# Node in-degree counts moved from the vector engine's window compare to the tensor engine, with message sums and counts added in one pass over a joint SBUF tensor

A Trainium2 kernel in raw Bass, reviewed for correctness before it was run.

## The reference

~~~python
import numpy as np
import jax
import jax.numpy as jnp
def _softmax(x, axis=-1):
    return jax.nn.softmax(x, axis=axis)
def _gelu(x):
    return jax.nn.gelu(x, approximate=True)
def _silu(x):
    return jax.nn.silu(x)
def _sigmoid(x):
    return jax.nn.sigmoid(x)
def _layernorm(x, axis=-1, eps=1e-05):
    m = jnp.mean(x, axis=axis, keepdims=True)
    v = jnp.var(x, axis=axis, keepdims=True)
    return (x - m) / jnp.sqrt(v + eps)
def _scatter_add(tgt, idx, src, axis=0):
    return tgt.at[idx].add(src)
def _segment_sum(src, seg, n):
    return jax.ops.segment_sum(src, seg, n)
kernel_name = 'mk_gnn_preln_d1_gnn_r8_ce48a6'
def setup_inputs(seed: int=0):
    np.random.seed(seed)
    _w = jnp.asarray
    def _rec_inputs():
        import jax
        import jax.numpy as jnp
        _gk = jax.random.key(seed)
        x = -0.000202 + 1 * jax.random.normal(jax.random.fold_in(_gk, 1), (12500, 128), jnp.float32)
        src = jax.random.randint(jax.random.fold_in(_gk, 2), (400000,), 0, 12500, jnp.int32)
        dst = jax.random.randint(jax.random.fold_in(_gk, 3), (400000,), 0, 12500, jnp.int32)
        _o = jnp.argsort(dst, stable=True)
        src = src[_o]
        dst = dst[_o]
        edge_attr_32 = 0.000196303 + 1.00016 * jax.random.normal(jax.random.fold_in(_gk, 11), (400000, 32), jnp.float32)
        return (x, src, dst, edge_attr_32)
    x, src, dst, edge_attr_32 = _rec_inputs()
    def _L0_gnn_setup():
        import jax, jax.numpy as jnp
        import numpy as np
        N, E = (6250, 100000)
        ND, ED, OD = (128, 32, 128)
        key = jax.random.key(seed)
        ks = jax.random.split(key, 12)
        inp = {'x': jax.random.normal(ks[0], (N, ND), dtype=jnp.float32), 'ei': jax.random.randint(ks[1], (2, E), 0, N, dtype=jnp.int64), 'ea': jax.random.normal(ks[2], (E, ED), dtype=jnp.float32), 'w1': jax.random.normal(ks[3], (2 * ND + ED, OD), dtype=jnp.float32) / np.sqrt(2 * ND + ED), 'b1': jnp.zeros((OD,), dtype=jnp.float32), 'w2': jax.random.normal(ks[4], (OD, OD), dtype=jnp.float32) / np.sqrt(OD), 'b2': jnp.zeros((OD,), dtype=jnp.float32), 'w_ih': jax.random.normal(ks[5], (OD, 3 * ND), dtype=jnp.float32) / np.sqrt(OD), 'b_ih': jnp.zeros((3 * ND,), dtype=jnp.float32), 'w_hh': jax.random.normal(ks[6], (ND, 3 * ND), dtype=jnp.float32) / np.sqrt(ND), 'b_hh': jnp.zeros((3 * ND,), dtype=jnp.float32)}
        return inp
    _L0_gnn_all = _L0_gnn_setup()
    _L0_gnn_in = {k: v for k, v in _L0_gnn_all.items() if k in ('w1', 'b1', 'w2', 'b2', 'w_ih', 'b_ih', 'w_hh', 'b_hh')}
    del _L0_gnn_all
    return {'x': x, 'src': src, 'dst': dst, 'edge_attr_32': edge_attr_32, 'L0_gnn_w1': _L0_gnn_in['w1'], 'L0_gnn_b1': _L0_gnn_in['b1'], 'L0_gnn_w2': _L0_gnn_in['w2'], 'L0_gnn_b2': _L0_gnn_in['b2'], 'L0_gnn_w_ih': _L0_gnn_in['w_ih'], 'L0_gnn_b_ih': _L0_gnn_in['b_ih'], 'L0_gnn_w_hh': _L0_gnn_in['w_hh'], 'L0_gnn_b_hh': _L0_gnn_in['b_hh']}
def reference(x, src, dst, edge_attr_32, L0_gnn_w1, L0_gnn_b1, L0_gnn_w2, L0_gnn_b2, L0_gnn_w_ih, L0_gnn_b_ih, L0_gnn_w_hh, L0_gnn_b_hh):
    import jax
    import jax.numpy as jnp
    def _L0_gnn_ref(x, ei, ea, w1, b1, w2, b2, w_ih, b_ih, w_hh, b_hh):
        import jax, jax.numpy as jnp
        import numpy as np
        N, E = (6250, 100000)
        ND, ED, OD = (128, 32, 128)
        s, d = (ei[0], ei[1])
        h = jnp.concatenate([x[s], x[d], ea], axis=-1)
        m = jax.nn.relu(h @ w1 + b1) @ w2 + b2
        agg = jax.ops.segment_sum(m, d, num_segments=x.shape[0])
        gi = agg @ w_ih + b_ih
        gh = x @ w_hh + b_hh
        i_r, i_z, i_n = jnp.split(gi, 3, axis=-1)
        h_r, h_z, h_n = jnp.split(gh, 3, axis=-1)
        r = jax.nn.sigmoid(i_r + h_r)
        z = jax.nn.sigmoid(i_z + h_z)
        n = jnp.tanh(i_n + r * h_n)
        return (1.0 - z) * n + z * x
    edge_index = jnp.stack([src, dst])
    h = jnp.maximum(_layernorm(x, axis=-1), 0.0)
    x = x + _L0_gnn_ref(h, edge_index, edge_attr_32, L0_gnn_w1, L0_gnn_b1, L0_gnn_w2, L0_gnn_b2, L0_gnn_w_ih, L0_gnn_b_ih, L0_gnn_w_hh, L0_gnn_b_hh)
    return x
_drawn_inputs = setup_inputs
def setup_inputs(seed=0):
    import zlib
    import numpy as np
    out = dict(_drawn_inputs(seed))
    spreads = {'L0_gnn_b1': (0.0, 0.1),
     'L0_gnn_b2': (0.0, 0.1),
     'L0_gnn_b_ih': (0.0, 0.766),
     'L0_gnn_b_hh': (0.0, 0.8)}
    factors = {}
    for name, (base, spread) in spreads.items():
        noise = np.random.default_rng([zlib.crc32(name.encode()), seed]).standard_normal(out[name].shape)
        drawn = base * np.exp(spread * noise) if base else spread * noise
        out[name] = jnp.asarray(drawn.astype(out[name].dtype))
    for name, factor in factors.items():
        out[name] = (out[name] * factor).astype(out[name].dtype)
    return out
~~~

## The kernel before

This version passed the check below.

Parts that the change does not touch are left out, as marked.

~~~python
from contextlib import ExitStack
import concourse.bass as bass
from concourse import mybir
ALU = mybir.AluOpType
ACT = mybir.ActivationFunctionType
AX = mybir.AxisListType
F32 = mybir.dt.float32
I32 = mybir.dt.int32
U8 = mybir.dt.uint8
U16 = mybir.dt.uint16
P = 128
EPS = 1e-05
N = 12500
NT = -(-N // P)
NPAD = NT * P
NB = 7
LOADS_AHEAD = 4
N_ZERO_DVE = N // 3
POOL_FROM = 2
ACT_FROM = 6
BATCHES = NT // NB
TAIL = N - (NT - 1) * P
assert BATCHES % 2 == 0 and BATCHES * NB == NT
E = 400000
T = 5
G = 5
GE = T * P
GROUPS = E // GE
CHUNKS = GROUPS // G
TILES = GROUPS * T
assert CHUNKS * G * GE == E
ED = 32
WB = P - ED
W = WB - 1
BMAX = N - W
GW = P // 4
GBMAX = N - GW
GB = 8
FN = N // CHUNKS
assert FN * CHUNKS == N
LAG = 2
LN = LAG * FN
SETS = ((0, 1, 2), (3, 4))
NSETS = len(SETS)
SET_OF = {s: k for k, members in enumerate(SETS) for s in members}
STARTS = {members[0]: k for k, members in enumerate(SETS)}
ENDS = {members[-1]: k for k, members in enumerate(SETS)}
ONEHOT_PLACE = (0, 1, 2, 0, 1)
AHEAD = 3
PGAP = P + 4
PICKED = (2, 3, 4)
NPICKS = len(PICKED) * P
N_ACT = (40, 40, 40, 40, 40)
N_DVE = (40, 32, 40, 32, 40)
PER_TURN = tuple(a + d for a, d in zip(N_ACT, N_DVE))
FIRST = tuple(sum(PER_TURN[:k]) for k in range(G + 1))
ROOM = max(PER_TURN)
ABREAST = 16
# ... lines 59 to 65 left out
SCRATCH = 8192
HT_AT = SCRATCH + P
IN_RANGE = "src holds node indices, 0 to N - 1, and they are made into places in a row of hT"
assert HT_AT + 4 * N <= 2 ** 16
BASE_IN_RANGE = "a window's base is a least node index, and a minimum holds it so that the window ends with the nodes"
D = 128
GATES = 3 * D
ROW = D + 4
def sums_of(k):
    return len(SETS[k]) + 1
def gather_tiles(s):
    return T - 1 if s in PICKED else T
def gnn_kernel(nc, x, src_cols, dst_cols, dst_rows, src_tiles, dst_tiles, ea_t, w1, b1, w2, b2, w_ih, b_ih, w_hh, b_hh, out):
    p_rows = nc.dram_tensor("p_rows", [NPAD, D], F32, kind="Internal").ap()
    base_f_dram = nc.dram_tensor("base_f_dram", [CHUNKS, NSETS], F32, kind="Internal").ap()
    part_f_dram = nc.dram_tensor("part_f_dram", [CHUNKS, G], F32, kind="Internal").ap()
    part_i_dram = nc.dram_tensor("part_i_dram", [CHUNKS, GB], U16, kind="Internal").ap()
    base_i_dram = nc.dram_tensor("base_i_dram", [CHUNKS, NSETS], I32, kind="Internal").ap()
    q_rows = nc.dram_tensor("q_rows", [NPAD, D], F32, kind="Internal").ap()
    pick_dram = nc.dram_tensor("pick_dram", [CHUNKS, NPICKS], U16, kind="Internal").ap()
    sum_rows = nc.dram_tensor("sum_rows", [NPAD, ROW], F32, kind="Internal").ap()
    with ExitStack() as ctx:
        def sb(name, shape, dt=F32):
            return ctx.enter_context(nc.sbuf_tensor(name, shape, dt))
        def sem(name):
            return ctx.enter_context(nc.semaphore(name))
        def sems(name, n):
            return [sem(f"{name}{i}") for i in range(n)]
        hT = sb("hT", [P, NPAD])
        acc = sb("acc", [P, NPAD])
        xt = acc[:, :].rearrange("p (n f) -> p n f", f=D)
        low = sb("low", [P, NPAD])
        deg = low[0:1, :]
        SW = NB * D
        stage = [low[:, k * SW:(k + 1) * SW].rearrange("p (n f) -> p n f", f=D) for k in range(2)]
        at = 2 * SW
        dst_nat = low[0:CHUNKS, at:at + G * GE].bitcast(I32)
        at += G * GE
        w1_src = low[:, at:at + D]
        at += D
        w2_sb = low[:, at:at + D]
        at += D
        w2T = low[:, at:at + D]
        at += D
        wih_sb = low[:, at:at + GATES]
        at += GATES
        xn = [low[:, at + k * NB * D:at + (k + 1) * NB * D] for k in range(2)]
        at += 2 * NB * D
        hT_batch = [low[:, at + k * NB * D:at + (k + 1) * NB * D] for k in range(2)]
        at += 2 * NB * D
        base_i = low[ED:ED + 1, at:at + CHUNKS * NSETS].bitcast(I32)
        at += CHUNKS * NSETS
        part_i = low[ED:ED + 1, at:at + CHUNKS * GB // 2].bitcast(U16)
        at += CHUNKS * GB // 2
        assert at <= NPAD
        picks = low[2 * ED:2 * ED + 1, NPAD - G * ROOM // 2:NPAD].bitcast(U16)
        assert at <= NPAD - G * ROOM // 2
        dst_int = sb("dst_int", [P, G * T], I32)
        dst_rel = sb("dst_rel", [P, G * T])
        rows = sb("rows", [P, G, T, D])
        onehot = sb("onehot", [P, 1 + max(ONEHOT_PLACE), T, GW + GB])
        places = onehot[:, :, :, :].rearrange("p g t w -> p (g t w)")[0:CHUNKS, 0:NPICKS].bitcast(I32)
        short_places = onehot[:, :, :, :].rearrange("p g t w -> p (g t w)")[0:CHUNKS, NPICKS:NPICKS + NPICKS // 2].bitcast(U16)
        base_bc = sb("base_bc", [P, CHUNKS * NSETS])
        part_bc = sb("part_bc", [P, CHUNKS * G])
        lhs = sb("lhs", [P, G, T, PGAP])
        dst_row = sb("dst_row", [WB, G, GE], I32)
        node_at = sb("node_at", [P, CHUNKS * NSETS])
        iota_p = sb("iota_p", [P, 1])
        rhs = sb("rhs", [P, NSETS, D])
        h_win = sb("h_win", [P, W])
        w1_dst = sb("w1_dst", [P, D])
        w1_keep = sb("w1_keep", [P, D])
        picked = sb("picked", [P, NPICKS])
        picked_bytes, hT_bytes = picked[:, :].bitcast(U8), hT[:, :].bitcast(U8)
        idx = sb("idx", [P, G, T], I32)
        count = sb("count", [WB, G])
        set_count = sb("set_count", [WB, NSETS])
        ident = sb("ident", [P, P])
        iota_w = sb("iota_w", [P, W])
        w2ih = sb("w2ih", [P, GATES])
        whh_sb = sb("whh_sb", [P, GATES])
        b2_col = sb("b2_col", [P, 1])
        b2ih = sb("b2ih", [1, GATES])
        bih_col = sb("bih_col", [P, 3])
        bhh_col = sb("bhh_col", [P, 3])
        brz_col = sb("brz_col", [P, 2])
# ... lines 153 to 184 left out
        g_sum, g_new = (rows[:, k, 0:2, :].rearrange("p t f -> p (t f)")[:, 0:ROW] for k in (1, 2))
        g_bc, g_eq, g_dup = (rows[:, 3, k, :] for k in range(3))
        g_earlier = rows[:, 4, 0, :]
        g_zero = rows[:, 4, 1:3, :].rearrange("p t f -> p (t f)")[:, 0:ROW]
        g_b1, g_one = rhs[0:1, 0, :], lhs[0:1, 0, 0, 0:P]
        g_cols = sb("g_cols", [P, 4])
        g_dstf, g_count, g_isdup, g_outf = (g_cols[:, k:k + 1] for k in range(4))
        ps = ctx.enter_context(nc.psum_tensor("ps", [P, 4096], F32))
        pre_ps = [ps[:, 1024 + k * 1024:1024 + k * 1024 + GE] for k in range(2)]
        seg_ps = ps[:, 3072:3072 + G * GW]
        count_ps = ps[0:1, 3072 + G * GW:3072 + G * GW + W]
        g_dst_ps = ps[:, 0:P]
        gate_ps = ps[:, 3584:3584 + 4 * FN].rearrange("p (g n) -> p g n", g=4)
        back_ps = ps[0:FN, 3584:3584 + D]
        gate_ps1 = ps[0:1, 3584:3584 + P]
        q_ps = ps[0:W, 0:D]
        iota_ps = ps[:, 512:512 + W]
        last_ps = [ps[:, b * 512:b * 512 + LN] for b in (0, 1, 2, 4)]
        last_back = ps[0:FN, 3584:3584 + LAG * D].rearrange("p (k f) -> p k f", k=LAG)
        xT_ps = [ps[:, k * 1024:k * 1024 + NB * D] for k in range(2)]
# ... lines 205 to 215 left out
            "stats_done", "aggr_done", "std_ready", "rstd_done", "shift_ready"))
        scaled, xn_dve_ready, xn_pool_ready, xn_act_ready, xT_ready, hT_ready, hT_kept = (sems(n, 2) for n in (
            "scaled", "xn_dve_ready", "xn_pool_ready", "xn_act_ready", "xT_ready", "hT_ready", "hT_kept"))
        p_ready, p_copied, p_stored = (sems(n, 2) for n in ("p_ready", "p_copied", "p_stored"))
        dst_rel_ready, ones_set, acc_zeroed, deg_zeroed, iota_kept = (sem(n) for n in (
            "dst_rel_ready", "ones_set", "acc_zeroed", "deg_zeroed", "iota_kept"))
        idx_in, ea_in, dst_row_in, rows_in = (sems(n, G) for n in ("idx_in", "ea_in", "dst_row_in", "rows_in"))
        onehot_ready, lhs_ready, pre_ready = (sems(n, G) for n in ("onehot_ready", "lhs_ready", "pre_ready"))
        summed, message_ready, seg_ready = (sems(n, G) for n in ("summed", "message_ready", "seg_ready"))
        h_win_ready, q_ready, rhs_ready, acc_added, counted = (sems(n, NSETS) for n in (
            "h_win_ready", "q_ready", "rhs_ready", "acc_added", "counted"))
        gates_ready, rz_ready, n_pre_ready, cand_ready, upd_ready, back_ready, out_ready, x_fin_in, stored = (sem(n) for n in (
            "gates_ready", "rz_ready", "n_pre_ready", "cand_ready", "upd_ready", "back_ready", "out_ready", "x_fin_in", "stored"))
        fin_chain = sem("fin_chain")
        picked_dve, picked_act = (sem(n) for n in ("picked_dve", "picked_act"))
        pick_in = sems("pick_in", G)
        src_in, places_ready, places_stored = (sem(n) for n in ("src_in", "places_ready", "places_stored"))
        g_zeroed, g_mask_set, g_scattered, g_chain, g_b1_in = (sem(n) for n in ("g_zeroed", "g_mask_set", "g_scattered", "g_chain", "g_b1_in"))
        g_h_ready, g_q_ready, g_q_copied, g_q_stored = (sem(n) for n in ("g_h_ready", "g_q_ready", "g_q_copied", "g_q_stored"))
        g_src_in, g_dst_in = pick_in[3:5]
# ... lines 236 to 239 left out
        block = ctx.enter_context(nc.Block())
        def wait(eng, s, value):
            if not (isinstance(value, int) and value <= 0):
                eng.wait_ge(s, value)
# ... lines 244 to 276 left out
        def _(sp):
# ... lines 278 to 281 left out
            def store(i, par):
                sp.wait_ge(p_copied[par], i + 1)
                sp.dma_start(pv[:, bass.ds((i * 2 + par) * NB, NB), :], stage[par]).then_inc(p_stored[par], 16)
            def load_next(i, par):
# ... lines 286 to 305 left out
            xv = x[0:(NT - 1) * P, :].rearrange("(n p) f -> p n f", p=P)
            sp.dma_start(xt[:, k * NB:NT - 1, :], xv[:, k * NB:NT - 1, :]).then_inc(x_in[1], 16)
            store(i, 1)
            def load_indices(c, s):
                wait(sp, rows_in[s], c * (16 * gather_tiles(s)))
                sp.dma_start(idx[:, s, :], src_cols[bass.ds(c * (G * P) + s * P, P), :]).then_inc(idx_in[s], 16)
            for s in range(G):
                load_indices(0, s)
            part = G * GE // LOADS_AHEAD
            def load_ranges(k):
                sp.dma_start(dst_nat[:, k * part:(k + 1) * part], dst_rows[:, k * part:(k + 1) * part]).then_inc(dstn_in, 16)
            store(turns + 0, 0)
            load_ranges(0)
            load_ranges(1)
            store(turns + 0, 1)
            sp.dma_start(rhs[WB:P, :, :], w1[2 * D:2 * D + ED, :].unsqueeze(1).to_broadcast([ED, NSETS, D])).then_inc(weights_in, 16)
            sp.dma_start(rhs[W:WB, :, :], b1.unsqueeze(0).unsqueeze(0).to_broadcast([1, NSETS, D])).then_inc(weights_in, 16)
            store(turns + 1, 0)
            load_ranges(2)
# ... lines 325 to 340 left out
            def load_picks(c, s):
                wait(sp, picked_act, (c - 1) * G + s + 1)
                wait(sp, picked_dve, (c - 1) * G + s + 1)
                sp.dma_start(picks[:, s * ROOM:s * ROOM + PER_TURN[s]],
                             pick_dram[bass.ds(c, 1), FIRST[s]:FIRST[s + 1]]).then_inc(pick_in[s], 16)
            def load_destinations(c):
                wait(sp, dst_rel_ready, c)
                sp.dma_start(dst_int[:], dst_cols[:, bass.ds(c * (G * T), G * T)]).then_inc(dst_in, 16)
            def load_group(c, s):
                wait(sp, lhs_ready[s], c)
                sp.dma_start(dst_row[:, s, :], dst_rows[bass.ds(c, 1), s * GE:(s + 1) * GE].to_broadcast([WB, GE])).then_inc(dst_row_in[s], 16)
                wait(sp, pre_ready[s], c)
                sp.dma_start(lhs[WB:P, s, :, 0:P],
                             ea_t[:, bass.ds(c * (G * GE) + s * GE, GE)].rearrange("f (t p) -> f t p", t=T)).then_inc(ea_in[s], 16)
            def chunk(c):
                for s in range(G):
# ... lines 357 to 365 left out
            def fast():
# ... lines 367 to 373 left out
                for par in range(2):
                    sp.wait_ge(p_stored[par], BATCHES // 2 * 16)
                    sp.wait_ge(hT_kept[par], BATCHES // 2)
                sp.dma_start(deg[0:1, 0:N], acc[0:1, 0:N]).then_inc(deg_zeroed, 16)
                sp.wait_ge(ranges_ready, 1)
                sp.wait_ge(w2ih_copied, 2)
                over_chunks(sp, chunk)
            def general():
# ... lines 382 to 387 left out
                with sp.Fori(0, TILES) as t:
                    sp.wait_ge(g_scattered, t * 16 + 16)
                    sp.dma_start(g_src, src_tiles[bass.ds(t, 1), :].rearrange("o p -> p o")).then_inc(g_src_in, 16)
                    sp.dma_start(g_dst, dst_tiles[bass.ds(t, 1), :].rearrange("o p -> p o")).then_inc(g_dst_in, 16)
                    sp.dma_start(lhs[WB:P, 0, 0, 0:P], ea_t[:, bass.ds(t * P, P)]).then_inc(g_ea_in, 16)
                sp.wait_ge(g_scattered, TILES * 16 + 16)
                def load_sums(j):
                    wait(sp, g_sumsT_ready, j)
                    sp.dma_start(g_sum, sum_rows[bass.ds(j * P, P), :]).then_inc(g_sums_in, 16)
                load_sums(0)
                with sp.Fori(1, NT) as j:
                    load_sums(j)
            choose(sp, fast, general)
        @block.gpsimd
        def _(pool):
            nc.gpsimd.memset(ident[:], 0.0).then_inc(ident_zeroed, 1)
            nc.gpsimd.memset(xt[:, NT - 1, :], 0.0).then_inc(pad_zeroed, 1)
            nc.gpsimd.memset(zero_col[:], 0.0)
            nc.gpsimd.iota(iota_w[:], [[1, W]], base=0, channel_multiplier=0, allow_small_or_imprecise_dtypes=True)
            nc.gpsimd.iota(iota_p[:], [[1, 1]], base=0, channel_multiplier=1, allow_small_or_imprecise_dtypes=True)
            nc.gpsimd.iota(floor_c[:], [[1, 1]], base=-FN, channel_multiplier=FN, allow_small_or_imprecise_dtypes=True)
            pool.wait_ge(ident_zeroed, 1)
            nc.gpsimd.affine_select(out=ident[:], in_=ident[:], compare_op=ALU.not_equal, fill=1.0, base=0,
                                    pattern=[[-1, P]], channel_multiplier=1).then_inc(consts_ready, 1)
            def normalise(i, par, first):
                pool.wait_ge(shift_ready[par], i + 1)
                if not first:
                    pool.wait_ge(xT_ready[par], i)
# ... lines 416 to 418 left out
                scale, offset = (v[:, par, POOL_FROM:ACT_FROM].unsqueeze(2).to_broadcast([P, k, D]) for v in (rstd, shift))
                nc.gpsimd.tensor_tensor(y, xr, scale, ALU.mult).then_inc(scaled[par], 1)
                pool.wait_ge(scaled[par], i + 1)
                nc.gpsimd.tensor_tensor(y, y, offset, ALU.add).then_inc(xn_pool_ready[par], 1)
            for par in range(2):
                normalise(0, par, True)
# ... lines 425 to 427 left out
            for par in range(2):
                pool.wait_ge(p_stored[par], BATCHES // 2 * 16)
            arrived_reg = pool.alloc_register("indices_arrived")
            def chunk(c):
# ... lines 432 to 435 left out
                for s in range(G):
                    pool.wait_ge(p_stored[1], BATCHES // 2 * 16)
                    pool.wait_ge(idx_in[s], arrived)
                    wait(pool, seg_ready[s], c)
                    for t in range(gather_tiles(s)):
                        pool.indirect_dma_start(
# ... lines 442 to 444 left out
            def general():
                for s in range(G):
                    pool.wait_ge(rows_in[s], 16 * gather_tiles(s))
                nc.gpsimd.memset(g_zero, 0.0).then_inc(g_zeroed, 1)
                nc.gpsimd.memset(g_one, 1.0).then_inc(g_zeroed, 1)
                nc.gpsimd.memset(g_earlier, 1.0).then_inc(g_zeroed, 1)
                pool.wait_ge(g_zeroed, 3)
                nc.gpsimd.affine_select(out=g_earlier, in_=g_earlier, compare_op=ALU.is_gt, fill=0.0, base=0,
# ... lines 453 to 460 left out
                with pool.Fori(0, TILES) as t:
                    pool.reg_add(arrived, t * 16, 16)
                    pool.wait_ge(p_stored[1], BATCHES // 2 * 16)
                    pool.wait_ge(g_src_in, arrived)
                    pool.wait_ge(g_dst_in, arrived)
# ... lines 466 to 680 left out
        def _(dve):
# ... lines 682 to 759 left out
            nc.vector.tensor_scalar(viol[0:CHUNKS, 0:1], viol[0:CHUNKS, 0:1], float(GW - 1), None, ALU.subtract)
            dve.wait_ge(consts_ready, 1)
            link(nc.vector.tensor_tensor(viol[0:CHUNKS, 1:2], floor_c[0:CHUNKS, :], viol[0:CHUNKS, 1:2], ALU.subtract))
            nc.vector.tensor_tensor(viol[0:CHUNKS, 2:3], viol[0:CHUNKS, 0:1], viol[0:CHUNKS, 1:2], ALU.max).then_inc(viol_ready, 1)
            dve.wait_ge(src_in, 16)
            nc.vector.tensor_scalar(short_places, places, 4, HT_AT, ALU.mult, ALU.add).then_inc(places_ready, 1)
            for par in range(2):
                dve.wait_ge(xT_ready[par], BATCHES // 2)
            nc.vector.memset(acc[:, 0:N_ZERO_DVE], 0.0).then_inc(acc_zeroed, 1)
            dve.wait_ge(bias_in, 48)
            nc.vector.tensor_tensor(brz_col[:], bih_col[:, 0:2], bhh_col[:, 0:2], ALU.add)
            dve.wait_ge(base_bc_in, 32)
            dve.wait_ge(base_i_in, 32)
            nc.vector.tensor_scalar(node_at[:], base_bc[:], iota_p[:], None, ALU.add).then_inc(ones_set, 1)
            nc.vector.memset(lhs[2 * ED:WB, :, :, 0:P], 1.0).then_inc(ones_set, 1)
            dve.wait_ge(hT_kept[0], BATCHES // 2)
            nc.vector.tensor_copy(iota_ps, iota_w[:]).then_inc(iota_kept, 1)
            dve.wait_ge(ones_set, 2)
            dve.wait_ge(iota_kept, 1)
            def relative(c):
                dve.wait_ge(dst_in, c * 16 + 16)
                wait(dve, onehot_ready[G - 1], c)
                nc.vector.tensor_tensor(dst_rel[:].rearrange("p (g t) -> p g t", g=G), dst_int[:].rearrange("p (g t) -> p g t", g=G),
                                        part_bc[:, bass.ds(c * G, G)].unsqueeze(2).to_broadcast([P, G, T]),
                                        ALU.subtract).then_inc(dst_rel_ready, 1)
            def build_onehot(c, s):
                user = onehot_holder(c, s)
                if user:
                    dve.wait_ge(seg_ready[user[1]], user[0] + 1)
                dve.wait_ge(dst_rel_ready, c + 1)
                nc.vector.tensor_tensor(onehot[:, ONEHOT_PLACE[s], :, 0:GW],
                                        dst_rel[:, s * T:(s + 1) * T].unsqueeze(2).to_broadcast([P, T, GW]),
                                        iota_ps[:, 0:GW].unsqueeze(1).to_broadcast([P, T, GW]), ALU.is_equal).then_inc(onehot_ready[s], 1)
            def build_lhs(c, s):
                dve.wait_ge(dst_row_in[s], c * 16 + 16)
                wait(dve, pre_ready[s], c)
                wait(dve, counted[SET_OF[s]], c)
                nc.vector.tensor_scalar(lhs[0:W, s, :, 0:P], dst_row[0:W, s, :].rearrange("w (t p) -> w t p", t=T),
                                        node_at[0:W, bass.ds(c * NSETS + SET_OF[s], 1)], 0.0, ALU.is_equal, ALU.add,
                                        accum_out=count[0:W, s:s + 1]).then_inc(lhs_ready[s], 1)
            def sum_counts(c, k):
                members = SETS[k]
                for s in members:
                    dve.wait_ge(lhs_ready[s], c + 1)
                wait(dve, seg_ready[members[-1]], c)
                nc.vector.tensor_reduce(set_count[0:W, k:k + 1], count[0:W, members[0]:members[-1] + 1], AX.X, ALU.add).then_inc(counted[k], 1)
            def wait_picks(c, s):
                dve.wait_ge(pick_in[s], c * 16 + 16)
                for slot in slots_in(s):
                    wait(dve, pre_ready[PICKED[slot]], c)
            def load_picks(s, part):
                at = s * ROOM + N_ACT[s]
                _, found = nc.values_load_multi_w_load_instructions(
                    picks[0:1, at + part[0]:at + part[1]], (mybir.EngineType.DVE,),
                    min_val=HT_AT, max_val=HT_AT + 4 * (N - 1), skip_runtime_bounds_check_because=IN_RANGE)
                return found
            def pick_columns(s, part, found):
                for k, place in enumerate(found, FIRST[s] + N_ACT[s] + part[0]):
                    last = nc.vector.tensor_copy(picked_bytes[:, 4 * k:4 * k + 4], hT_bytes[:, bass.ds(place - HT_AT, 4)])
                if part[1] == N_DVE[s]:
                    last.then_inc(picked_dve, 1)
            def add_pre(c, s):
                k = gather_tiles(s)
                dve.wait_ge(pre_ready[s], c + 1)
                dve.wait_ge(rows_in[s], c * (16 * k) + 16 * k)
                r = rows[:, s, 0:k, :].rearrange("p t f -> p (t f)")
                nc.vector.tensor_tensor(r, r, pre_ps[s % 2][:, 0:k * D], ALU.add).then_inc(summed[s], 1)
            def load_bases(c):
                _, parts = nc.values_load_multi_w_load_instructions(
                    part_i[0:1, bass.ds(c * GB, GB)], (mybir.EngineType.DVE,), min_val=0, max_val=GBMAX,
                    skip_runtime_bounds_check_because=BASE_IN_RANGE)
                _, bases = nc.values_load_multi_w_load_instructions(
                    base_i[0:1, bass.ds(c * NSETS, NSETS)], (mybir.EngineType.DVE,), min_val=0, max_val=BMAX,
                    skip_runtime_bounds_check_because=BASE_IN_RANGE)
                return parts, bases
            def add_segments(c, k, found):
                parts, bases = found
                dve.wait_ge(seg_ready[SETS[k][-1]], c + 1)
                old = set_before(c, k)
                if old:
                    dve.wait_ge(acc_added[old[1]], (old[0] + 1) * sums_of(old[1]))
                for at, s in enumerate(SETS[k]):
                    if at:
                        dve.wait_ge(acc_added[k], c * sums_of(k) + at)
                    part = acc[:, bass.ds(parts[s], GW)]
                    nc.vector.tensor_tensor(part, part, seg_ps[:, s * GW:(s + 1) * GW], ALU.add).then_inc(acc_added[k], 1)
                row = deg[0:1, bass.ds(bases[k], W)]
                nc.vector.tensor_tensor(row, row, count_ps, ALU.add).then_inc(acc_added[k], 1)
            def candidate_pre(n):
                dve.wait_ge(rz_ready, n + 1)
                nc.vector.scalar_tensor_tensor(out=upd[:], in0=gate_ps[:, 3, :], scalar=bhh_col[:, 2:3], in1=rz[:, 0, :],
                                               op0=ALU.add, op1=ALU.mult).then_inc(fin_chain, 1)
                dve.wait_ge(fin_chain, n * 3 + 1)
                nc.vector.tensor_tensor(cand[:], upd[:], gate_ps[:, 2, :], ALU.add).then_inc(n_pre_ready, 1)
            def update(n):
                dve.wait_ge(cand_ready, n + 1)
                h = hT[:, bass.ds(n * FN, FN)]
# ... lines 857 to 859 left out
                dve.wait_ge(fin_chain, n * 3 + 3)
                nc.vector.tensor_tensor(upd[:], upd[:], cand[:], ALU.add).then_inc(upd_ready, 1)
            def residual(n):
                dve.wait_ge(back_ready, n + 1)
                dve.wait_ge(x_fin_in, n * 16 + 16)
                wait(dve, stored, n * 16)
                nc.vector.tensor_tensor(out_fin[:], x_fin[:], back_ps, ALU.add).then_inc(out_ready, 1)
            def step(c, s, bases):
                n, ending = finishing(c)
# ... lines 869 to 871 left out
                        dve.wait_ge(deg_zeroed, 16)
                    add_segments(done[0], ENDS[done[1]], bases)
                old = before(c, s, 2)
                parts, found = parts_of(N_DVE[s]), []
                wait_picks(c, s)
                if s == 1 and old:
                    add_pre(*old)
                    found.append(load_picks(s, parts[0]))
                build_lhs(c, s)
                if s in ENDS:
                    sum_counts(c, ENDS[s])
                found.append(load_picks(s, parts[len(found)]))
                if s != 1 and old:
                    add_pre(*old)
                    found.append(load_picks(s, parts[1]))
                if old:
                    build_onehot(*old)
                for part in parts[len(found):]:
                    found.append(load_picks(s, part))
                for part, places_found in zip(parts, found):
# ... lines 892 to 910 left out
            def finish_last():
                n = CHUNKS - LAG
                dve.wait_ge(rz_ready, n + 1)
                nc.vector.scalar_tensor_tensor(out=last_upd, in0=last_ps[3], scalar=bhh_col[:, 2:3], in1=last_rz[:, 0, :],
                                               op0=ALU.add, op1=ALU.mult).then_inc(fin_chain, 1)
                dve.wait_ge(fin_chain, n * 3 + 1)
                nc.vector.tensor_tensor(last_cand, last_upd, last_ps[2], ALU.add).then_inc(n_pre_ready, 1)
                dve.wait_ge(cand_ready, n + 1)
                nc.vector.tensor_tensor(last_upd, hT[:, N - LN:N], last_cand, ALU.subtract).then_inc(fin_chain, 1)
# ... lines 920 to 922 left out
                dve.wait_ge(fin_chain, n * 3 + 3)
                nc.vector.tensor_tensor(last_upd, last_upd, last_cand, ALU.add).then_inc(upd_ready, 1)
                dve.wait_ge(x_fin_in, n * 16 + 16)
                dve.wait_ge(back_ready, n + 1)
                nc.vector.tensor_tensor(last_out, last_x, last_back, ALU.add).then_inc(out_ready, 1)
            def fast():
                dve.wait_ge(places_stored, 16)
# ... lines 930 to 976 left out
            link(nc.vector.tensor_reduce(flag_f[:], violT_ps, AX.X, ALU.max))
            nc.vector.tensor_scalar(flag_i[:], flag_f[:], 0.0, None, ALU.is_gt).then_inc(flag_ready, 1)
            choose(dve, fast, general)
        @block.tensor
        def _(pe):
            pe.wait_ge(consts_ready, 1)
            pe.wait_ge(w1_in, 16)
            def transpose_rows(i, par, first):
# ... lines 985 to 992 left out
            def products(i, par, first):
                pe.wait_ge(hT_ready[par], i + 1)
                if not first:
                    pe.wait_ge(p_copied[par], i)
                for t in range(NB):
                    last = nc.tensor.matmul(p_ps[par][:, t * D:(t + 1) * D], hT_batch[par][:, t * D:(t + 1) * D], w1_src,
# ... lines 999 to 1014 left out
            for par in range(2):
                pe.wait_ge(hT_kept[par], BATCHES // 2)
                pe.wait_ge(p_copied[par], BATCHES // 2)
            pe.wait_ge(weights_in, 16 * 7)
            nc.tensor.transpose(setup_ps[:, 0:D], w2_sb, ident[:]).then_inc(w2T_ready, 1)
            pe.wait_ge(w2T_copied, 1)
            nc.tensor.matmul(setup_ps[:, 0:GATES], w2T, wih_sb, start=True, stop=True).then_inc(w2ih_ready, 1)
            pe.wait_ge(w2ih_copied, 1)
            pe.wait_ge(bias_in, 48)
            nc.tensor.matmul(setup_ps[0:1, 0:GATES], b2_col[:], wih_sb, start=True, stop=True).then_inc(w2ih_ready, 1)
            pe.wait_ge(w2ih_copied, 2)
            pe.wait_ge(viol_ready, 1)
            nc.tensor.transpose(violT_ps, viol[0:CHUNKS, 2:3], ident[0:CHUNKS, 0:CHUNKS]).then_inc(violT_ready, 1)
            def window_product(c, k):
                old = set_before(c, k)
                if old:
                    pe.wait_ge(rhs_ready[old[1]], old[0] + 1)
                pe.wait_ge(h_win_ready[k], c + 1)
                nc.tensor.matmul(q_ps, h_win[:], w1_dst[:], start=True, stop=True).then_inc(q_ready[k], 1)
            def pre_activation(c, s):
                old = before(c, s, {0: 1, 1: 3}.get(s, 2))
# ... lines 1036 to 1038 left out
                pe.wait_ge(rhs_ready[k], c + 1)
                pe.wait_ge(lhs_ready[s], c + 1)
                pe.wait_ge(ea_in[s], c * 16 + 16)
                for t in range(T):
# ... lines 1043 to 1053 left out
                last.then_inc(pre_ready[s], 1)
            def segment_sums(c, s):
                k = SET_OF[s]
                pe.wait_ge(onehot_ready[s], c + 1)
                pe.wait_ge(message_ready[s], c * 2 + 2 if s in PICKED else c + 1)
                old = set_before(c, k)
                if s in STARTS and old:
                    pe.wait_ge(acc_added[old[1]], (old[0] + 1) * sums_of(old[1]))
                for t in range(T):
                    done = nc.tensor.matmul(seg_ps[:, s * GW:(s + 1) * GW], rows[:, s, t, :], onehot[:, ONEHOT_PLACE[s], t, 0:GW],
                                            start=(t == 0), stop=(t == T - 1))
                if s in ENDS:
                    pe.wait_ge(counted[k], c + 1)
                    done = nc.tensor.transpose(count_ps, set_count[0:W, k:k + 1], ident[0:W, 0:W])
                done.then_inc(seg_ready[s], 1)
            def gates(n):
                if not (isinstance(n, int) and n == 0):
                    wait(pe, out_ready, n)
                a, d, h = (v[:, bass.ds(n * FN, FN)] for v in (acc, deg, hT))
                for g in range(3):
                    cols = slice(g * D, (g + 1) * D)
                    nc.tensor.matmul(gate_ps[:, g, :], w2ih[:, cols], a, start=True, stop=False)
                    last = nc.tensor.matmul(gate_ps[:, g, :], b2ih[0:1, cols], d, start=False, stop=(g == 2))
                    if g < 2:
                        nc.tensor.matmul(gate_ps[:, g, :], whh_sb[:, cols], h, start=False, stop=True)
                nc.tensor.matmul(gate_ps[:, 3, :], whh_sb[:, 2 * D:3 * D], h, start=True, stop=True).then_inc(gates_ready, 1)
            def back(n):
                pe.wait_ge(upd_ready, n + 1)
                nc.tensor.transpose(back_ps, upd[:], ident[:]).then_inc(back_ready, 1)
            def step(c, s):
                n, ending = finishing(c)
# ... lines 1085 to 1096 left out
                if s == 4 and n is not None:
                    pe.wait_ge(acc_added[NSETS - 1], c * sums_of(NSETS - 1))
                    gates(n)
            def chunk(c):
# ... lines 1101 to 1105 left out
            def fast():
# ... lines 1107 to 1112 left out
                back(CHUNKS - LAG - 1)
                pe.wait_ge(rhs_ready[NSETS - 1], CHUNKS)
                pe.wait_ge(summed[G - 2], CHUNKS)
                pe.wait_ge(summed[G - 1], CHUNKS)
# ... lines 1117 to 1121 left out
                segment_sums(c, G - 1)
                pe.wait_ge(acc_added[NSETS - 1], CHUNKS * sums_of(NSETS - 1))
                a, d = acc[:, N - LN:N], deg[0:1, N - LN:N]
                for g in (2, 0, 1):
# ... lines 1126 to 1136 left out
            def general():
                pe.wait_ge(g_zeroed, 3)
                pe.wait_ge(g_b1_in, 16)
                def q_tile(j):
                    pe.wait_ge(g_h_ready, j + 1)
                    wait(pe, g_q_copied, j)
                    nc.tensor.matmul(seg_ps[:, 0:D], g_bc, w1_dst[:], start=True, stop=False)
                    nc.tensor.matmul(seg_ps[:, 0:D], g_one, g_b1, start=False, stop=True).then_inc(g_q_ready, 1)
                q_tile(0)
                with pe.Fori(1, NT) as j:
                    q_tile(j)
                with pe.Fori(0, TILES) as t:
                    pe.wait_ge(g_bc_ready, t + 1)
                    nc.tensor.transpose(g_dst_ps, g_bc, ident[:]).then_inc(g_bcT_ready, 1)
                    pe.wait_ge(g_ea_in, t * 16 + 16)
                    nc.tensor.matmul(pre_ps[0][:, 0:D], lhs[WB:P, 0, 0, 0:P], rhs[WB:P, 0, :], start=True,
                                     stop=True).then_inc(g_pre_ready, 1)
                    pe.wait_ge(g_message_ready, t + 1)
                    nc.tensor.matmul(seg_ps[:, 0:D], g_eq, g_p, start=True, stop=True).then_inc(g_seg_ready, 1)
                def transpose_sums(j):
                    pe.wait_ge(g_sums_in, j * 16 + 16)
# ... lines 1158 to 1166 left out
_OUTS = [((N, D), "float32")]
def kernel(**inputs):
# ... lines 1169 to 1189 left out
    for name, a in laid.items():
        arrays[f"in_{name}_dram"] = a
        args.append(nc.dram_tensor(f"in_{name}_dram", a.shape, _mybir.dt.from_np(a.dtype), kind="ExternalInput").ap())
    for i, (shape, dtype) in enumerate(_OUTS):
        dt = _mybir.dt.from_np(_np.dtype(dtype))
        args.append(nc.dram_tensor(f"out_{i}_dram", shape, dt, kind="ExternalOutput").ap())
# ... lines 1196 to 1199 left out
~~~

## The change

The number of edges per destination node is no longer accumulated while the window one-hot `lhs` is built. For each group, the tensor engine instead multiplies a column of ones by the one-hot it already uses for the segment sums. `acc` and `low` become two planes of one tensor `sums`, so a single vector add per group takes both the message sums and the counts out of PSUM. The small index tables leave `low`, and the rest of that plane and of the PSUM region is initialised so that the full-height add reads defined data.

~~~diff
--- before.py
+++ after.py
@@ -71,9 +71,9 @@
 D = 128
 GATES = 3 * D
 ROW = D + 4
 def sums_of(k):
-    return len(SETS[k]) + 1
+    return len(SETS[k])
 def gather_tiles(s):
     return T - 1 if s in PICKED else T
 def gnn_kernel(nc, x, src_cols, dst_cols, dst_rows, src_tiles, dst_tiles, ea_t, w1, b1, w2, b2, w_ih, b_ih, w_hh, b_hh, out):
     p_rows = nc.dram_tensor("p_rows", [NPAD, D], F32, kind="Internal").ap()
@@ -91,11 +91,11 @@
             return ctx.enter_context(nc.semaphore(name))
         def sems(name, n):
             return [sem(f"{name}{i}") for i in range(n)]
         hT = sb("hT", [P, NPAD])
-        acc = sb("acc", [P, NPAD])
+        sums = sb("sums", [P, 2, NPAD])
+        acc, low = sums[:, 0, :], sums[:, 1, :]
         xt = acc[:, :].rearrange("p (n f) -> p n f", f=D)
-        low = sb("low", [P, NPAD])
         deg = low[0:1, :]
         SW = NB * D
         stage = [low[:, k * SW:(k + 1) * SW].rearrange("p (n f) -> p n f", f=D) for k in range(2)]
         at = 2 * SW
@@ -112,15 +112,13 @@
         xn = [low[:, at + k * NB * D:at + (k + 1) * NB * D] for k in range(2)]
         at += 2 * NB * D
         hT_batch = [low[:, at + k * NB * D:at + (k + 1) * NB * D] for k in range(2)]
         at += 2 * NB * D
-        base_i = low[ED:ED + 1, at:at + CHUNKS * NSETS].bitcast(I32)
-        at += CHUNKS * NSETS
-        part_i = low[ED:ED + 1, at:at + CHUNKS * GB // 2].bitcast(U16)
-        at += CHUNKS * GB // 2
         assert at <= NPAD
-        picks = low[2 * ED:2 * ED + 1, NPAD - G * ROOM // 2:NPAD].bitcast(U16)
-        assert at <= NPAD - G * ROOM // 2
+        low_end = at
+        base_i = sb("base_i", [1, CHUNKS * NSETS], I32)[:, :]
+        part_i = sb("part_i", [1, CHUNKS * GB], U16)[:, :]
+        picks = sb("picks", [1, G * ROOM], U16)[:, :]
         dst_int = sb("dst_int", [P, G * T], I32)
         dst_rel = sb("dst_rel", [P, G * T])
         rows = sb("rows", [P, G, T, D])
         onehot = sb("onehot", [P, 1 + max(ONEHOT_PLACE), T, GW + GB])
@@ -138,10 +136,9 @@
         w1_keep = sb("w1_keep", [P, D])
         picked = sb("picked", [P, NPICKS])
         picked_bytes, hT_bytes = picked[:, :].bitcast(U8), hT[:, :].bitcast(U8)
         idx = sb("idx", [P, G, T], I32)
-        count = sb("count", [WB, G])
-        set_count = sb("set_count", [WB, NSETS])
+        ones_col = sb("ones_col", [P, 1])
         ident = sb("ident", [P, P])
         iota_w = sb("iota_w", [P, W])
         w2ih = sb("w2ih", [P, GATES])
         whh_sb = sb("whh_sb", [P, GATES])
@@ -190,10 +187,10 @@
         g_cols = sb("g_cols", [P, 4])
         g_dstf, g_count, g_isdup, g_outf = (g_cols[:, k:k + 1] for k in range(4))
         ps = ctx.enter_context(nc.psum_tensor("ps", [P, 4096], F32))
         pre_ps = [ps[:, 1024 + k * 1024:1024 + k * 1024 + GE] for k in range(2)]
-        seg_ps = ps[:, 3072:3072 + G * GW]
-        count_ps = ps[0:1, 3072 + G * GW:3072 + G * GW + W]
+        seg_ps = ps[:, 3072:3072 + G * 2 * GW]
+        group_ps = seg_ps.rearrange("p (g k n) -> p g k n", g=G, k=2)
         g_dst_ps = ps[:, 0:P]
         gate_ps = ps[:, 3584:3584 + 4 * FN].rearrange("p (g n) -> p g n", g=4)
         back_ps = ps[0:FN, 3584:3584 + D]
         gate_ps1 = ps[0:1, 3584:3584 + P]
@@ -221,10 +218,10 @@
             "dst_rel_ready", "ones_set", "acc_zeroed", "deg_zeroed", "iota_kept"))
         idx_in, ea_in, dst_row_in, rows_in = (sems(n, G) for n in ("idx_in", "ea_in", "dst_row_in", "rows_in"))
         onehot_ready, lhs_ready, pre_ready = (sems(n, G) for n in ("onehot_ready", "lhs_ready", "pre_ready"))
         summed, message_ready, seg_ready = (sems(n, G) for n in ("summed", "message_ready", "seg_ready"))
-        h_win_ready, q_ready, rhs_ready, acc_added, counted = (sems(n, NSETS) for n in (
-            "h_win_ready", "q_ready", "rhs_ready", "acc_added", "counted"))
+        h_win_ready, q_ready, rhs_ready, acc_added = (sems(n, NSETS) for n in (
+            "h_win_ready", "q_ready", "rhs_ready", "acc_added"))
         gates_ready, rz_ready, n_pre_ready, cand_ready, upd_ready, back_ready, out_ready, x_fin_in, stored = (sem(n) for n in (
             "gates_ready", "rz_ready", "n_pre_ready", "cand_ready", "upd_ready", "back_ready", "out_ready", "x_fin_in", "stored"))
         fin_chain = sem("fin_chain")
         picked_dve, picked_act = (sem(n) for n in ("picked_dve", "picked_act"))
@@ -311,8 +308,9 @@
                 sp.dma_start(idx[:, s, :], src_cols[bass.ds(c * (G * P) + s * P, P), :]).then_inc(idx_in[s], 16)
             for s in range(G):
                 load_indices(0, s)
             part = G * GE // LOADS_AHEAD
+            sp.wait_ge(consts_ready, 1)
             def load_ranges(k):
                 sp.dma_start(dst_nat[:, k * part:(k + 1) * part], dst_rows[:, k * part:(k + 1) * part]).then_inc(dstn_in, 16)
             store(turns + 0, 0)
             load_ranges(0)
@@ -402,8 +400,11 @@
         def _(pool):
             nc.gpsimd.memset(ident[:], 0.0).then_inc(ident_zeroed, 1)
             nc.gpsimd.memset(xt[:, NT - 1, :], 0.0).then_inc(pad_zeroed, 1)
             nc.gpsimd.memset(zero_col[:], 0.0)
+            nc.gpsimd.memset(ones_col[:], 1.0)
+            nc.gpsimd.memset(low[:, 2 * SW:2 * SW + G * GE], 0.0)
+            nc.gpsimd.memset(low[:, low_end:NPAD], 0.0)
             nc.gpsimd.iota(iota_w[:], [[1, W]], base=0, channel_multiplier=0, allow_small_or_imprecise_dtypes=True)
             nc.gpsimd.iota(iota_p[:], [[1, 1]], base=0, channel_multiplier=1, allow_small_or_imprecise_dtypes=True)
             nc.gpsimd.iota(floor_c[:], [[1, 1]], base=-FN, channel_multiplier=FN, allow_small_or_imprecise_dtypes=True)
             pool.wait_ge(ident_zeroed, 1)
@@ -771,12 +772,14 @@
             dve.wait_ge(base_bc_in, 32)
             dve.wait_ge(base_i_in, 32)
             nc.vector.tensor_scalar(node_at[:], base_bc[:], iota_p[:], None, ALU.add).then_inc(ones_set, 1)
             nc.vector.memset(lhs[2 * ED:WB, :, :, 0:P], 1.0).then_inc(ones_set, 1)
+            dve.wait_ge(p_copied[1], BATCHES // 2)
+            nc.vector.memset(seg_ps, 0.0).then_inc(iota_kept, 1)
             dve.wait_ge(hT_kept[0], BATCHES // 2)
             nc.vector.tensor_copy(iota_ps, iota_w[:]).then_inc(iota_kept, 1)
             dve.wait_ge(ones_set, 2)
-            dve.wait_ge(iota_kept, 1)
+            dve.wait_ge(iota_kept, 2)
             def relative(c):
                 dve.wait_ge(dst_in, c * 16 + 16)
                 wait(dve, onehot_ready[G - 1], c)
                 nc.vector.tensor_tensor(dst_rel[:].rearrange("p (g t) -> p g t", g=G), dst_int[:].rearrange("p (g t) -> p g t", g=G),
@@ -792,18 +795,10 @@
                                         iota_ps[:, 0:GW].unsqueeze(1).to_broadcast([P, T, GW]), ALU.is_equal).then_inc(onehot_ready[s], 1)
             def build_lhs(c, s):
                 dve.wait_ge(dst_row_in[s], c * 16 + 16)
                 wait(dve, pre_ready[s], c)
-                wait(dve, counted[SET_OF[s]], c)
                 nc.vector.tensor_scalar(lhs[0:W, s, :, 0:P], dst_row[0:W, s, :].rearrange("w (t p) -> w t p", t=T),
-                                        node_at[0:W, bass.ds(c * NSETS + SET_OF[s], 1)], 0.0, ALU.is_equal, ALU.add,
-                                        accum_out=count[0:W, s:s + 1]).then_inc(lhs_ready[s], 1)
-            def sum_counts(c, k):
-                members = SETS[k]
-                for s in members:
-                    dve.wait_ge(lhs_ready[s], c + 1)
-                wait(dve, seg_ready[members[-1]], c)
-                nc.vector.tensor_reduce(set_count[0:W, k:k + 1], count[0:W, members[0]:members[-1] + 1], AX.X, ALU.add).then_inc(counted[k], 1)
+                                        node_at[0:W, bass.ds(c * NSETS + SET_OF[s], 1)], None, ALU.is_equal).then_inc(lhs_ready[s], 1)
             def wait_picks(c, s):
                 dve.wait_ge(pick_in[s], c * 16 + 16)
                 for slot in slots_in(s):
                     wait(dve, pre_ready[PICKED[slot]], c)
@@ -827,25 +822,19 @@
             def load_bases(c):
                 _, parts = nc.values_load_multi_w_load_instructions(
                     part_i[0:1, bass.ds(c * GB, GB)], (mybir.EngineType.DVE,), min_val=0, max_val=GBMAX,
                     skip_runtime_bounds_check_because=BASE_IN_RANGE)
-                _, bases = nc.values_load_multi_w_load_instructions(
-                    base_i[0:1, bass.ds(c * NSETS, NSETS)], (mybir.EngineType.DVE,), min_val=0, max_val=BMAX,
-                    skip_runtime_bounds_check_because=BASE_IN_RANGE)
-                return parts, bases
-            def add_segments(c, k, found):
-                parts, bases = found
+                return parts
+            def add_segments(c, k, parts):
                 dve.wait_ge(seg_ready[SETS[k][-1]], c + 1)
                 old = set_before(c, k)
                 if old:
                     dve.wait_ge(acc_added[old[1]], (old[0] + 1) * sums_of(old[1]))
                 for at, s in enumerate(SETS[k]):
                     if at:
                         dve.wait_ge(acc_added[k], c * sums_of(k) + at)
-                    part = acc[:, bass.ds(parts[s], GW)]
-                    nc.vector.tensor_tensor(part, part, seg_ps[:, s * GW:(s + 1) * GW], ALU.add).then_inc(acc_added[k], 1)
-                row = deg[0:1, bass.ds(bases[k], W)]
-                nc.vector.tensor_tensor(row, row, count_ps, ALU.add).then_inc(acc_added[k], 1)
+                    part = sums[:, :, bass.ds(parts[s], GW)]
+                    nc.vector.tensor_tensor(part, part, group_ps[:, s, :, :], ALU.add).then_inc(acc_added[k], 1)
             def candidate_pre(n):
                 dve.wait_ge(rz_ready, n + 1)
                 nc.vector.scalar_tensor_tensor(out=upd[:], in0=gate_ps[:, 3, :], scalar=bhh_col[:, 2:3], in1=rz[:, 0, :],
                                                op0=ALU.add, op1=ALU.mult).then_inc(fin_chain, 1)
@@ -877,10 +866,8 @@
                 if s == 1 and old:
                     add_pre(*old)
                     found.append(load_picks(s, parts[0]))
                 build_lhs(c, s)
-                if s in ENDS:
-                    sum_counts(c, ENDS[s])
                 found.append(load_picks(s, parts[len(found)]))
                 if s != 1 and old:
                     add_pre(*old)
                     found.append(load_picks(s, parts[1]))
@@ -1059,13 +1046,13 @@
                 old = set_before(c, k)
                 if s in STARTS and old:
                     pe.wait_ge(acc_added[old[1]], (old[0] + 1) * sums_of(old[1]))
                 for t in range(T):
-                    done = nc.tensor.matmul(seg_ps[:, s * GW:(s + 1) * GW], rows[:, s, t, :], onehot[:, ONEHOT_PLACE[s], t, 0:GW],
+                    nc.tensor.matmul(group_ps[:, s, 0, :], rows[:, s, t, :], onehot[:, ONEHOT_PLACE[s], t, 0:GW],
+                                     start=(t == 0), stop=(t == T - 1))
+                for t in range(T):
+                    done = nc.tensor.matmul(group_ps[0:1, s, 1, :], ones_col[:], onehot[:, ONEHOT_PLACE[s], t, 0:GW],
                                             start=(t == 0), stop=(t == T - 1))
-                if s in ENDS:
-                    pe.wait_ge(counted[k], c + 1)
-                    done = nc.tensor.transpose(count_ps, set_count[0:W, k:k + 1], ident[0:W, 0:W])
                 done.then_inc(seg_ready[s], 1)
             def gates(n):
                 if not (isinstance(n, int) and n == 0):
                     wait(pe, out_ready, n)
~~~

## The check

The check is the build for the chip, then a run in the instruction-level simulator with its race detector on. The run must end, and the outputs must be finite and agree with the reference within bounds. The ways it can end:

A. it passes
B. a data race: two accesses to the same memory (SBUF, PSUM or DRAM) that nothing orders, a PSUM bank conflict among them
C. a semaphore race: a wait that different increments can meet, or an increment or clear that is not ordered with a wait and can change what the wait sees
D. deadlock or hang: instructions wait on each other for ever, whether the build finds the cycle, the simulator stops, or the run times out
E. NaN or inf turns up in an output or on the way
F. wrong values: finite, but they differ from the reference by more than the check allows
G. a read of memory that was never written or still holds another tile's data, or an access out of bounds
H. the build refuses the kernel: no space, an operand or instruction that the hardware rules do not allow, or a check of the builder such as low-precision accumulation
I. the chip stops the program with an error

## The review, before the run

**PSUM bank 6.** `seg_ps` is now `ps[:, 3072:3392]`, which is 320 fp32 columns inside one 512-column bank. `group_ps` gives each group 32 sum columns and 32 count columns. Every group uses `start=True`, which clears the bank's written-bits. The five sum matmuls finish before the five count matmuls begin, and groups run in order, so no group is open when another clears the bits; data stays.

The add reads all 128 partitions of the count half, while the matmul writes only partition 0. The rest comes from `nc.vector.memset(seg_ps, 0.0)`, so those rows add zero.

DVE reads after `seg_ready[SETS[k][-1]]`. PE starts the next set only after `acc_added[old[1]]` reaches its full count, so PE and DVE do not meet in this bank.

**Setup memset.** It waits for `p_copied[1]` to reach 7, which fits the second projection buffer lying in banks 6 and 7. `iota_kept` then counts two increments and DVE waits for 2. PE's first segment matmul follows `onehot_ready`, which comes later. The positions of `setup_ps` and `violT_ps` are not shown. PE may be writing them at this moment, and either one in bank 6 would be a race. This place deserves the least trust.

**Semaphore counts.** `sums_of` is 3 and 2, matching one increment per group. The waits `c * sums_of(k) + at`, `(old[0] + 1) * sums_of(old[1])` and `CHUNKS * sums_of(NSETS - 1)` use the same function. `counted` disappears with its increments and every shown wait. `seg_ready` still rises once per group, now on the last count matmul. It therefore still covers reuse of `rows` and `onehot`.

**Initialisation of `low`.** The add now touches all partitions.
- Columns 0:1792 (stage) are fully written by the projection copies.
- Columns 1792:4992 are `dst_nat`, loaded only on 125 partitions; Pool zeroes all 128 first.
- Columns 4992:9344 (weights, `xn`, `hT_batch`) have full height.
- Columns 9344:12544 are zeroed by Pool.

Integer patterns read as fp32 are tiny finite values. Only partition 0 is used as `deg`.

**Order on `low`.** The zeroing of `dst_nat` precedes its loads through `sp.wait_ge(consts_ready, 1)`. Pool reaches that increment without needing SP, so no cycle forms. Old readers of `low` all include partition 0, so they already had to finish before the `deg` DMA; the first add waits for `deg_zeroed`. `base_i`, `part_i` and `picks`, which stay live in the loop, were moved out.

**Adds against gates.** `gates(n)` reads columns below (c-1)*100 while chunk c adds at or above them, as enforced by `floor_c`. The two-plane operand has step 12544, so exact footprints stay disjoint. A detector using bounding ranges would see an overlap.

**`ones_col`.** It is written by Pool before the instruction that raises `consts_ready`, on which PE waits. `zero_col` and `iota_w` already rely on the same order.

**Shapes.** `sums[:, :, bass.ds(parts[s], GW)]` and `group_ps[:, s, :, :]` are both [128, 2, 32]. Step 12544 fits 16 bits. The count matmul has a [128, 1] stationary operand and a [1, 32] output, the form already used with `b2_col`. The new `tensor_scalar` call has the same form as the one for `node_at`.

**Values.** The range check allows a group at most 32 nodes, so the one-hot counts every edge exactly once. Zeros and ones sum exactly in fp32.

**Space.** The change adds 1000 + 2000 + 800 bytes per partition and drops about 24 net. The tensors shown come to about 210 KB and the hidden ones perhaps 4 KB more. If `SCRATCH = 8192` is the DMA scratch, about 221 KB is available and this fits. With 16 KiB of scratch, it would be very close.

Chances: A 77%, B 8%, C 2%, D 2%, E 1%, F 2%, G 2%, H 5%, I 1%.

Forecast: A.

## The result

The version passed the check.

## An earlier try

An earlier version of this change read memory that it had not written, or went out of bounds:

~~~text
RuntimeError: Attempt to read data for sbuf tensor sums (id: 7) accessed memory that's partially uninitialized
~~~

From that version to this one:

~~~diff
--- before.py
+++ after.py
@@ -108,18 +108,19 @@
         w2T = low[:, at:at + D]
         at += D
         wih_sb = low[:, at:at + GATES]
         at += GATES
         xn = [low[:, at + k * NB * D:at + (k + 1) * NB * D] for k in range(2)]
         at += 2 * NB * D
         hT_batch = [low[:, at + k * NB * D:at + (k + 1) * NB * D] for k in range(2)]
         at += 2 * NB * D
         assert at <= NPAD
+        low_end = at
         base_i = sb("base_i", [1, CHUNKS * NSETS], I32)[:, :]
         part_i = sb("part_i", [1, CHUNKS * GB], U16)[:, :]
         picks = sb("picks", [1, G * ROOM], U16)[:, :]
         dst_int = sb("dst_int", [P, G * T], I32)
         dst_rel = sb("dst_rel", [P, G * T])
         rows = sb("rows", [P, G, T, D])
         onehot = sb("onehot", [P, 1 + max(ONEHOT_PLACE), T, GW + GB])
         places = onehot[:, :, :, :].rearrange("p g t w -> p (g t w)")[0:CHUNKS, 0:NPICKS].bitcast(I32)
         short_places = onehot[:, :, :, :].rearrange("p g t w -> p (g t w)")[0:CHUNKS, NPICKS:NPICKS + NPICKS // 2].bitcast(U16)
@@ -302,18 +303,19 @@
             xv = x[0:(NT - 1) * P, :].rearrange("(n p) f -> p n f", p=P)
             sp.dma_start(xt[:, k * NB:NT - 1, :], xv[:, k * NB:NT - 1, :]).then_inc(x_in[1], 16)
             store(i, 1)
             def load_indices(c, s):
                 wait(sp, rows_in[s], c * (16 * gather_tiles(s)))
                 sp.dma_start(idx[:, s, :], src_cols[bass.ds(c * (G * P) + s * P, P), :]).then_inc(idx_in[s], 16)
             for s in range(G):
                 load_indices(0, s)
             part = G * GE // LOADS_AHEAD
+            sp.wait_ge(consts_ready, 1)
             def load_ranges(k):
                 sp.dma_start(dst_nat[:, k * part:(k + 1) * part], dst_rows[:, k * part:(k + 1) * part]).then_inc(dstn_in, 16)
             store(turns + 0, 0)
             load_ranges(0)
             load_ranges(1)
             store(turns + 0, 1)
             sp.dma_start(rhs[WB:P, :, :], w1[2 * D:2 * D + ED, :].unsqueeze(1).to_broadcast([ED, NSETS, D])).then_inc(weights_in, 16)
             sp.dma_start(rhs[W:WB, :, :], b1.unsqueeze(0).unsqueeze(0).to_broadcast([1, NSETS, D])).then_inc(weights_in, 16)
             store(turns + 1, 0)
@@ -394,18 +396,20 @@
                 with sp.Fori(1, NT) as j:
                     load_sums(j)
             choose(sp, fast, general)
         @block.gpsimd
         def _(pool):
             nc.gpsimd.memset(ident[:], 0.0).then_inc(ident_zeroed, 1)
             nc.gpsimd.memset(xt[:, NT - 1, :], 0.0).then_inc(pad_zeroed, 1)
             nc.gpsimd.memset(zero_col[:], 0.0)
             nc.gpsimd.memset(ones_col[:], 1.0)
+            nc.gpsimd.memset(low[:, 2 * SW:2 * SW + G * GE], 0.0)
+            nc.gpsimd.memset(low[:, low_end:NPAD], 0.0)
             nc.gpsimd.iota(iota_w[:], [[1, W]], base=0, channel_multiplier=0, allow_small_or_imprecise_dtypes=True)
             nc.gpsimd.iota(iota_p[:], [[1, 1]], base=0, channel_multiplier=1, allow_small_or_imprecise_dtypes=True)
             nc.gpsimd.iota(floor_c[:], [[1, 1]], base=-FN, channel_multiplier=FN, allow_small_or_imprecise_dtypes=True)
             pool.wait_ge(ident_zeroed, 1)
             nc.gpsimd.affine_select(out=ident[:], in_=ident[:], compare_op=ALU.not_equal, fill=1.0, base=0,
                                     pattern=[[-1, P]], channel_multiplier=1).then_inc(consts_ready, 1)
             def normalise(i, par, first):
                 pool.wait_ge(shift_ready[par], i + 1)
                 if not first:
~~~

## Which parts matter

Each of these was run through the same check:

- the change without its part at lines 406 to 778 (from `nc.gpsimd.iota(iota_w[:], [[1, W]], base=0, channel_multiplier=0, allo`) of the kernel before: read memory that it had not written, or went out of bounds ("RuntimeError: Attempt to read data for sbuf tensor ones_col (id: 27) accessed memory that's uninitialized")

## Why

The riskiest part is the new operand. `part = sums[:, :, bass.ds(parts[s], GW)]` reads and writes all 128 partitions of the count plane, where the old add touched only `deg[0:1, ...]`.

**Initialisation of `low`.** With the layout counted out, `dst_nat` lies at columns 1792 to 4992 and is loaded on 125 partitions only. The named tables end at column 9344. From there on only partition 0 gets data, from the `deg` DMA, which ends at column 12500. The add therefore meets unwritten rows 125 to 127 in the first range and rows 1 to 127 in the last.

The earlier try fits this, though its message names the tensor and no range: it stopped with "sbuf tensor sums (id: 7) accessed memory that's partially uninitialized". The step to this version adds `nc.gpsimd.memset(low[:, 2 * SW:2 * SW + G * GE], 0.0)`, `nc.gpsimd.memset(low[:, low_end:NPAD], 0.0)` and `sp.wait_ge(consts_ready, 1)`. With those three lines it passes.

The SP wait puts the Pool memsets before `load_ranges`. A longer path seems to exist already. PE begins with `pe.wait_ge(consts_ready, 1)`, and `store(turns + 0, 0)` waits for a copy of PE's product before `load_ranges(0)`. Whether the direct wait was needed is not run.

**`ones_col`.** Pool writes it before the instruction that raises `consts_ready`, and PE waits for that. Leaving out the part at lines 406 to 778 stopped at "sbuf tensor ones_col (id: 27) accessed memory that's uninitialized". That part also held the `low` memsets, the `seg_ps` memset and the second `iota_kept` count. The run therefore settles only `ones_col`.

**Bank 6.** `seg_ps` spans columns 3072 to 3392, inside one bank. Each group closes its five sum matmuls before its count matmuls open, so no `start=True` clears the written-bits of an open sum. The Trainium skill's PSUM page says that a matmul leaves the data of inactive partitions untouched. Rows 1 to 127 of the count halves therefore keep the zeros from `nc.vector.memset(seg_ps, 0.0)`.

That memset waits for `p_copied[1]` to reach 7. DVE then waits for `iota_kept` to reach 2 before it builds any one-hot, so PE's wait on `onehot_ready` follows it. Had `seg_ready` stayed on the last sum matmul, DVE could have read the bank while PE wrote counts (not run).

**Counts of increments.** `sums_of` is now 3 and 2, one increment per group. Left at 4 and 3, the wait `(old[0] + 1) * sums_of(old[1])` for chunk 0's second set would ask for 4, on PE as on DVE. DVE raises only 3 by then, so both would hang (not run).

**Tables moved out.** `picks` sat on partition 64 at columns 12344 to 12544, and the adds reach column 12500. Left there, ScalarE's reads of `picks` would meet DVE's adds with nothing to order them (not run). `part_i` and `base_i` on partition 32 would have been rewritten while still in use (not run).

**Values.** A group on the fast path spans at most 32 nodes, so its one-hot has exactly one 1 per edge. The counts are whole numbers and exact in fp32. Only partition 0 of the plane is used as `deg`.

**Not settled.** No run isolates the `seg_ps` memset. Without it the extra rows might hold old projection values, and no shown line reads those rows as counts. The PSUM places of `setup_ps` and `violT_ps` are left out above; only the clean pass speaks for them.

## On a chip

The zeros in rows 1 to 31 of the count halves rest on the Trainium skill's PSUM page, which says that a matmul leaves the data of inactive partitions in its quadrant untouched. The unsignalled Pool memsets rely on a later Pool instruction's increment of `consts_ready`; by the GPSIMD page that instruction completes only when all eight cores are done and each core works in order, but the page does not say outright that an earlier instruction's writes are covered. Speed on a chip is shown by nothing here.

## The review in hindsight

The forecast was right. The deciding step was the column list for `low`: it set the full-height add against what each range holds. It found that `dst_nat` is "loaded only on 125 partitions; Pool zeroes all 128 first", and closed 9344:12544 with the second memset. The earlier try, which lacked both memsets, stopped on the same tensor; its message gives no range.

The recount of `sums_of` as 3 and 2 against the waits it lists was also sound, and so was the point that `seg_ready` now sits on the last count matmul. The review also gave the order that protects `ones_col`; the run with a part left out showed that its memset is needed, and did not test the order.

The place given least trust, `setup_ps` and `violT_ps`, could not be checked from the printed lines, and the pass shows no conflict there. The claims that the stage columns are fully written and that all old readers of `low` include partition 0 rest partly on lines left out; the pass agrees with them. One bound stayed loose: the SBUF total was left "very close" under one assumption, and the build accepted it.

## What to carry to other kernels

When an operand is widened from one partition to all of them, list each column range of the buffer and ask which partitions were ever written, even if nobody uses the extra rows. Then check that no other live data shares those rows. When the number of increments per trip changes, recompute every wait that uses the old number.
